# A change to a kernel

A Trainium2 kernel in raw Bass for eight cores. Each change is traced through the code before it is run; then its result is given, and at the end why.

## The inputs

The reference program's inputs, by name, type and shape, before any split over the cores:

~~~text
L0_attn_x: float32 [4, 4096, 1024]
L0_attn_qW: float32 [4, 256, 256]
L0_attn_qb: float32 [4, 256]
L0_attn_kW: float32 [4, 256, 256]
L0_attn_kb: float32 [4, 256]
L0_attn_vW: float32 [4, 256, 256]
L0_attn_vb: float32 [4, 256]
L0_attn_oW: float32 [4, 256, 256]
L0_attn_ob: float32 [4, 256]
L0_attn_J: float32 [1024]
L0_ffn_weight: float32 [1024, 1024]
L0_ffn_bias: float32 [1024]
L1_attn_Wq: float32 [1024, 1024]
L1_attn_bq: float32 [1024]
L1_attn_Wk: float32 [1024, 128]
L1_attn_bk: float32 [128]
L1_attn_Wv: float32 [1024, 128]
L1_attn_bv: float32 [128]
L1_attn_Wo: float32 [1024, 1024]
L1_attn_bo: float32 [1024]
L1_ffn_W_r: float32 [1024, 1024]
L1_ffn_W_k: float32 [1024, 1024]
L1_ffn_W_v: float32 [1024, 1024]
L1_ffn_mu_r: float32 [1024]
L1_ffn_mu_k: float32 [1024]
~~~

## The kernel

This version passes the check below. Parts that the changes do not touch are left out, as marked.

~~~python
import numpy as np
import ml_dtypes
import contextlib
import concourse.bass as bass
import concourse.mybir as mybir
from concourse.bass_utils import run_bass_kernel_spmd
F32 = mybir.dt.float32
BF16 = mybir.dt.bfloat16
F32R = mybir.dt.float32r
I32 = mybir.dt.int32
AF = mybir.ActivationFunctionType
ALU = mybir.AluOpType
AX = mybir.AxisListType
MAGIC = float(np.float32(1.5 * 2 ** 23))
D = 1024
SEQ = 4096
SPAN = 2176
NSL = SPAN // 128
QUAT_TAB = {
# ... lines 20 to 23 left out
}
BIAS_SGN = np.array([[1, -1, -1, -1], [1, 1, 1, -1], [1, -1, 1, 1], [1, 1, -1, 1]],
                    np.float32)
TILES = [(2048, 128), (0, 512), (512, 512), (1024, 512), (1536, 512)]
NT = len(TILES)
STEPS = [(T, c, s) for T, (a, w) in enumerate(TILES) for c in range(8) for s in range(32 * w // 512)]
NST = len(STEPS)
# ... lines 31 to 43 stand in the diff
    plan = {e: {} for e in ("pe", "dve", "act", "pool", "sp")}
    def put(e, it, *what):
        plan[e].setdefault(it, []).append(what)
    def chunk(T, j, o, z, b):
        put("pool", o, "xb", T, j)
        for i in range(8):
            put("pe", o + 2 * i, "o", T, j, i)
# ... lines 51 to 57 stand in the diff
        for i, f in enumerate((16, 18, 22, 24, 28, 30, 34, 36)):
            put("pe", b + f, "f", T, j, i)
        put("dve", b + 38, "z2", T, j)
# ... lines 61 to 81 stand in the diff
            chunk(T - 1, j, B + (12, 30, 50, 76)[j], B + (28, 46, 71, 92)[j], B + 108 + 32 * j)
            put("sp", B + 156 + 32 * j, "xld", T, j)
        put("sp", B + 92, "wld", T - 1, "f")
        put("sp", B + 241, "wld", T, "o")
    L = NT - 1
    B = BASE[L]
    put("pool", B + 100, "w1qkv")
    put("sp", B + 220, "x2", 4)
    for i in range(2):
        put("sp", B + 230, "x2", i)
    E = NST + 8
    put("sp", E, "wld", L, "f")
    put("sp", E + 1, "x2", 2)
# ... lines 95 to 97 left out
    def prep(i, at):
        for n, e in enumerate(at):
            put("pe", e, "pre", *i, n)
            put("dve" if n == 1 else "act", e + 0.5, "prev", *i, n)
    def last(j, o, z1, n1, q, z2, n2):
        put("pool", NST - 8 + 2 * j, "xb", L, j)
        for i in range(8):
            put("pe", o + 0.1 * i, "o", L, j, i)
# ... lines 106 to 112 stand in the diff
        for i in range(8):
            put("pe", q + 10.4 + 0.1 * i, "f", L, j, i)
        put("dve", z2, "z2", L, j)
        put("act", z2 + 3, "r2", L, j)
        put("dve", n2, "n2", L, j)
        put("sp", n2, "y2", L, j)
    last(0, E + 5, E + 8.6, E + 15.2, E + 24.2, E + 42.4, E + 54)
# ... lines 120 to 126 left out
    for j in range(4):
        e = E + 80 + 5 * j
        put("pe", e, "yt", L, j)
        put("act", e + 0.4, "yte", L, j)
        prep((3, j), [e + 0.5 + 0.45 * n for n in range(10)])
    for e in plan:
        plan[e] = {it: plan[e][it] for it in sorted(plan[e])}
# ... lines 134 to 160 left out
class Counts:
# ... lines 162 to 164 left out
    def handle(self, sem):
        if sem not in self.handles:
            self.handles[sem] = self.stack.enter_context(self.nc.semaphore("S_" + sem))
            self.n[sem] = 0
        return self.handles[sem]
    def up(self, sem, *key, by=1):
        h = self.handle(sem)
        self.n[sem] += by
        self.value[(sem,) + key] = self.n[sem]
        return h, by
    def at(self, sem, *key):
        if self.known and (sem,) + key not in self.known:
            raise KeyError((sem,) + key)
        return self.handle(sem), self.known.get((sem,) + key, 1)
def build_program(known):
    nc = bass.Bass("TRN2", target_bir_lowering=False)
    def din(name, shape, dt=F32):
        return nc.dram_tensor(name, shape, dt, kind="ExternalInput").ap()
    XF = din("XF", [D, SEQ])
    XST = din("XST", [SPAN, D])
    QW = din("QW", [4, 256, 256]); QB4 = din("QB4", [128, 8])
# ... lines 186 to 189 left out
    FW = din("FW", [D, D]); FB = din("FB", [1, D])
# ... lines 191 to 198 left out
    QD = nc.dram_tensor("QD", [8, 128, SPAN], BF16, kind="Internal").ap()
    WOD = nc.dram_tensor("WOD", [128, 8 * D], BF16, kind="Internal").ap()
    FWD = nc.dram_tensor("FWD", [128, 8 * D], BF16, kind="Internal").ap()
    OBD = nc.dram_tensor("OBD", [1, D], F32, kind="Internal").ap()
# ... lines 203 to 205 left out
    with (
        nc.sbuf_tensor("TY2", [128, 18496], F32) as TY2t,
        nc.sbuf_tensor("TY3", [128, 18944], F32) as TY3t,
        nc.sbuf_tensor("TE", [128, 20480], BF16) as TEt,
        nc.sbuf_tensor("TX", [128, 5120], F32) as TXt,
        nc.sbuf_tensor("BIASB", [128, 64], F32) as BIASB_t,
        nc.sbuf_tensor("SMALL", [128, 192], F32) as SMALL_t,
        nc.sbuf_tensor("IDB", [128, 128], BF16) as IDB_t,
        nc.psum_tensor("PALL", [128, 4096], F32) as PALL_t,
        stack,
        nc.Block() as block,
    ):
        C = Counts(nc, stack, known)
        up, at = C.up, C.at
        TY2 = TY2t.ap(); TY3 = TY3t.ap(); TE = TEt.ap(); TX = TXt.ap()
        BIASB = BIASB_t.ap(); SMALL = SMALL_t.ap(); PALL = PALL_t.ap(); IDB = IDB_t.ap()
        def bview(t, byte_off, cols):
            return t.bitcast(BF16)[:, byte_off // 2:byte_off // 2 + cols]
        def fview(t, byte_off, cols):
            return t.bitcast(F32)[:, byte_off // 4:byte_off // 4 + cols]
        def PB(b, a, n, dt=None):
            if dt is not None:
                return PALL.bitcast(dt)[:, 1024 * b + a: 1024 * b + a + n]
            return PALL[:, 512 * b + a: 512 * b + a + n]
# ... lines 230 to 235 left out
        def KTB(sgn, w, ih, half):
            a = (0 if sgn > 0 else 2048) + (w * 2 + ih) * 256 + half * 128
            return bview(TE, 24576, 4096)[:, a:a + 128]
        def QTB(sgn, w, ih, half):
            a = (0 if sgn > 0 else 2048) + (w * 2 + ih) * 256 + half * 128
            return bview(TE, 32768, 4096)[:, a:a + 128]
        VWB = bview(TE, 0, 8 * D)
        VPOS = bview(TY2, 61440, 2048)
        OPOS = bview(TY2, 57344, 2048)
        def OSTG(comp):
            return bview(TY2, 40960 + comp * 4096, 2048)
        VBST = fview(TY2, 36864, 1024)
        OBST = fview(TY2, 32768, 1024)
        OBROW = fview(TY2, 28672, 1024)
        def XA(p, c, a, n):
            if p == 0:
                return bview(TE, 16384, 4096)[:, c * 512 + a:c * 512 + a + n]
            return bview(TY3, 65536, 4096)[:, c * 512 + a:c * 512 + a + n]
        def SQ(h, j, n):
            return TX[:, h * 2048 + j * 512:h * 2048 + j * 512 + n]
        VBB = TX[:, 4096:5120]
        ONEF = TX[:, 0:128]
# ... lines 258 to 263 stand in the diff
        def QB(c, a, n, p0=0, np_=128):
            return TE[p0:p0 + np_, 16384 + c * 512 + a:16384 + c * 512 + a + n]
        def Z(j):
            return TX[:, (j % 4) * 1024:(j % 4 + 1) * 1024]
        FBB = TX[:, 4096:5120]
        def ATT(T, c):
            k = (8 * T + c - 8) % 10 * 512 if T else 4096 + 128 * c
            return bview(TY3, 65536, 5120)[:, k:k + TILES[T][1]]
        TQ = fview(TY2, 65792, 512)
        MQ = fview(TY2, 67840, 512)
        XD = bview(TY2, 69888, 1024)
        XDT = bview(TY2, 71936, 1024)
        def Y2O(T, j):
            return XD if T < NT - 1 else bview(TY2, 51200 + 2048 * j, 1024)
        def TEV(T):
            return "teva" if T == NT - 1 else "tev"
        FWB = bview(TY2, 34816, 8 * D)
        def WFF(T):
            return WB if T < NT - 1 else FWB
# ... lines 283 to 312 left out
        B1BB, EX, RL, DF, MF = (fview(TX, 4096 * k, D) for k in range(5))
        XK, SG, KA, AT1 = (bview(TY2, 65792 + 2048 * k, D) for k in range(4))
# ... lines 315 to 319 left out
            return bview(TY3, 71712 + 128 * hh, 512).rearrange("p (x c) -> p x c", c=256)[64 * hh:64 * hh + 64, :, 0:64]
        MU = fview(TY3, 72480, 16)
        def DEN(t, a, n):
            return SMALL[:, (t % 2) * 16 + a:(t % 2) * 16 + a + n]
        def NEGM(t, a, n):
            return SMALL[:, 32 + (t % 2) * 16 + a:32 + (t % 2) * 16 + a + n]
        UNITS = a_units()
# ... lines 327 to 332 stand in the diff
        pbank = {w: n % 4 for n, w in enumerate(PREP)}
        def part_of(i, j):
            return (0, TILES[q_tile(i)][1]) if j < 0 else (128 * j, 128)
        def readout(w):
            return ("yte",) + w[:2] if w[2] == "yt" else ("prevv" if w[2] == 1 else "prev",) + w
        CP = c_plan()
        tbank = {w: n % 2 for n, w in enumerate(w for w in CP["pe"] if w[0] in ("tp", "at", "xt"))}
        LASTB = (NT - 1, TILES[-1][1] // 128 - 1)
        def prev_chunk(T, j):
            if T == "w":
                return ("w", j - 1) if j else None
            if j:
                return (T, j - 1)
            return (T - 1, TILES[T - 1][1] // 128 - 1) if T else ("w", 7)
        @block.sync
        def _(y):
            y.dma_start(out=SMALL[:, 0:8], in_=JV).then_inc(*up("jload", by=16))
            y.dma_start(out=SMALL[:, 8:16], in_=KB4).then_inc(*up("kb4", by=16))
            y.dma_start(out=VBST, in_=VBI.broadcast_to([128, D])).then_inc(*up("vbst", by=16))
            y.dma_start(out=SMALL[:, 16:24], in_=QB4).then_inc(*up("qb4", by=16))
            y.dma_start(out=OBST, in_=OBI.broadcast_to([128, D])).then_inc(*up("obst", by=16))
            for comp in range(4):
                y.wait_ge(*at("ostg", comp))
# ... lines 356 to 397 stand in the diff
                        else:
                            y.wait_ge(*(at("omm", T, TILES[T][1] // 128 - 1, 1) if T < NT - 1 else at("pv", NST - 1)))
                            y.dma_start(out=WFF(T), in_=FWD).then_inc(*up("wld", T, which, by=16))
                    elif name == "xld":
                        T, j = k
# ... lines 403 to 409 stand in the diff
                        T, j = k
                        r0 = TILES[T][0] + 128 * j
                        y.wait_ge(*at("n2", T, j))
                        y.dma_start(out=Y2SP[r0:r0 + 128, :], in_=Y2O(T, j)).then_inc(*up("y2sp", T, j, by=16))
                    elif name == "x2":
                        i, = k
                        a, w = TILES[q_tile(i)]
                        y.wait_ge(*at("y2sp", q_tile(i), w // 128 - 1))
                        y.wait_ge(*at("sc", BASE[4] + (4 + i if i < 4 else 3) * SPP[4] - 1))
                        y.dma_start_transpose((bview(TY3, 24576 + 8192 * i, 4096) if i < 4 else XLAST
                                               ).rearrange("p (c n) -> p c n", n=w), Y2SP[a:a + w, :]
                                              ).then_inc(*up("x2_%d" % i, by=16))
            for n in range(NST):
                beside(n)
                T, c, s = STEPS[n]
                if s == SPP[T] - 1 and T + 1 < NT:
                    y.wait_ge(*at("sc", n))
                    q_load(T + 1, c)
            for it in BP["sp"]:
                if it >= NST:
                    beside(it)
            y.wait_ge(*at("y2sp", *LASTB))
            y.dma_start(out=B1BB, in_=B1O.broadcast_to([128, D])).then_inc(*up("b1o", by=16))
            y.dma_start(out=BAND, in_=BANDM).then_inc(*up("band", by=16))
            y.dma_start(out=MU[:, 0:8], in_=MUR).then_inc(*up("mu", by=16))
            y.dma_start(out=MU[:, 8:16], in_=MUK).then_inc(*up("mu", by=16))
            for name, t in CP["sp"]:
                y.wait_ge(*at("n4", t))
                y.dma_start(out=YOUT[128 * t:128 * t + 128, :], in_=Z4(t)).then_inc(*up("yout%d" % (t % 2), t, by=16))
            y.wait_ge(*at("yout0", NSL - 1))
            y.wait_ge(*at("yout1", NSL - 2))
        @block.gpsimd
        def _(g):
            def table(dst, W_ap, sem):
                g.dma_start(out=dst.rearrange("p (w h c) -> p w h c", h=2, c=256),
                            in_=W_ap.rearrange("w (h p) c -> p w h c", p=128)).then_inc(*up(sem, by=16))
            def x_load(i):
                src = XF[:, 512 * i:512 * i + 512].rearrange("(c p) n -> p c n", p=128)
# ... lines 448 to 454 stand in the diff
            table(bview(TE, 24576, 2048), KW, "kpos")
            x_load(0)
            table(VPOS, VW, "vpos")
            table(bview(TE, 32768, 2048), QW, "qpos")
            x_load(1)
            table(OPOS, OW, "opos")
            g.dma_start(out=IDB, in_=IDENT).then_inc(*up("idb", by=16))
            g.wait_ge(*at("obst"))
            for w in range(4):
                for ob in range(4):
                    d_, s_ = OBROW[0:1, ob * 256:(ob + 1) * 256], OBST[0:1, w * 256:(w + 1) * 256]
                    sgn = float(BIAS_SGN[ob, w])
                    if w == 0:
                        op = g.tensor_scalar(d_, s_, sgn, None, ALU.mult)
                    else:
                        if ob == 0:
                            g.wait_ge(*at("obw", w - 1))
                        op = g.tensor_tensor(d_, d_, s_, ALU.add if sgn > 0 else ALU.subtract)
                op.then_inc(*(up("obw", w) if w < 3 else up("obrow")))
            for i in range(2, 8):
                x_load(i)
            def weight(dst, W_ap, sem):
                g.dma_start(out=dst.rearrange("p (c n) -> p c n", c=8), in_=W_ap.rearrange("(c p) n -> p c n", p=128)
# ... lines 478 to 484 stand in the diff
                        g.tensor_tensor(Z(j), Z(j), OBB, ALU.add).then_inc(*up("xb", T, j))
                    elif name == "xf":
                        T, j = k
                        g.wait_ge(*at("fbb"))
                        g.wait_ge(*at("quant", T, j))
                        g.tensor_tensor(Z(j), Z(j), FBB, ALU.add).then_inc(*up("xf", T, j))
                    elif name == "w1qkv":
                        g.wait_ge(*at("sc", BASE[4] + 2 * SPP[4] - 1))
                        weight(W1QB, W1Q, "w1q")
                        g.wait_ge(*at("sc", BASE[4] + 3 * SPP[4] - 1))
                        weight(W1KB, W1K, "w1k")
                        weight(W1VB, W1V, "w1v")
                        g.dma_start(out=B1VB, in_=B1V.broadcast_to([128, 128])).then_inc(*up("b1v", by=16))
                    elif name == "w1o":
                        g.wait_ge(*at("omm", NT - 1, 3, 1))
                        weight(W1OB, W1O, "w1o")
                    elif name == "wk":
                        g.wait_ge(*at("pv", NST - 1))
                        g.wait_ge(*at("xb", NT - 1, 3))
                        weight(WKB, WKT, "wk")
                    else:
                        g.wait_ge(*at("fmm", NT - 1, 3, 1))
# ... lines 507 to 509 left out
            g.wait_ge(*at("y2sp", *LASTB))
# ... lines 511 to 513 left out
            for name, t, *k in CP["pool"]:
                if name == "resl":
# ... lines 516 to 519 left out
                    g.dma_start(out=Z3(t), in_=Y2SP[128 * t:128 * t + 128, :]).then_inc(*up("resl%d" % (t % 2), t, by=16))
                elif name == "res":
                    g.wait_ge(*at("b1o"))
                    g.wait_ge(*at("resl%d" % (t % 2), t))
                    g.tensor_tensor(Z3(t), Z3(t), B1BB, ALU.add).then_inc(*up("res", t))
# ... lines 525 to 547 left out
                elif name == "sq":
# ... lines 549 to 554 left out
                    g.tensor_tensor(KA[:, 512 * nh:512 * nh + 512], rl, rl, ALU.mult).then_inc(*up("sq2", t, nh))
                else:
                    g.wait_ge(*at("u", t, 0))
                    g.wait_ge(*at("u", t, 1))
                    g.tensor_tensor(Z4(t), Z4(t), X3(t), ALU.add).then_inc(*up("z4", t))
        @block.scalar
        def _(s):
            s.wait_ge(*at("jred"))
            s.activation(SMALL[:, 32:40], SMALL[:, 24:32], AF.Sin, accum_out=SMALL[:, 40:41]).then_inc(*up("sin"))
            for u, (kind, i, h) in enumerate(UNITS):
# ... lines 565 to 568 left out
                for j in range(4):
                    oc = h + 2 * j
                    s.wait_ge(*at("amm", u, j))
                    if j == 0:
                        s.wait_ge(*at("bias"))
                        if u >= 2:
                            before = [w for w in range(u) if UNITS[w][0] != "v" and UNITS[w][2] == h][-1]
                            s.wait_ge(*at("aev", before, 3))
                    s.activation(SQ(h, j, n), PB(4 * (u % 2) + j, 0, n), AF.Square,
                                 bias=BIASB[:, col + oc:col + oc + 1]).then_inc(*up("sq", u, j))
                s.wait_ge(*at("ssum", u))
                s.activation(SQ(h, 0, n), SQ(h, 0, n), AF.Ln, bias=1e-6).then_inc(*up("sqln", u))
                s.wait_ge(*at("sqln", u))
                s.activation(SQ(h, 0, n), SQ(h, 0, n), AF.Exp, scale=-0.5).then_inc(*up("rn", u))
            def rstd_b(name, T, j):
                base = 96 + 16 * j if name == "r1" else 160
                var = SMALL[:, base + 13:base + 14]
                s.wait_ge(*at(name + "v", T, j))
                s.activation(var, var, AF.Ln, bias=1e-5).then_inc(*up(name + "ln", T, j))
                s.wait_ge(*at(name + "ln", T, j))
# ... lines 589 to 594 stand in the diff
                    if name == "tev":
                        s.wait_ge(*at("tmm", T, j))
                        s.wait_ge(*at("fmm", *prev_chunk(T, j), 1))
                        s.activation(XDT, PB(4, 0, 1024, BF16), AF.Copy).then_inc(*up("teva", T, j))
                        continue
                    if name == "yte":
                        s.wait_ge(*at("yt", T, j))
# ... lines 602 to 605 left out
                        continue
# ... lines 607 to 613 left out
                    else:
                        dst, col = Q1(oc - 2, a, w), 30 + oc
                        if (T, j, oc) == PREP[2]:
                            s.wait_ge(*at("pvf", NT - 1, 7))
# ... lines 618 to 620 left out
            s.activation(ECOL, BIASB[:, 63:64], AF.Exp).then_inc(*up("ec"))
# ... lines 622 to 631 left out
            s.wait_ge(*at("y2sp", *LASTB))
            for name, t, *k in CP["act"]:
                if name == "ex":
                    p, = k
                    s.wait_ge(*at("mx", t, p))
                    for hh in (0, 1):
# ... lines 638 to 640 left out
                        op = s.activation(PX(t, p)[:, hh * 384:hh * 384 + 384], PB(2 * (p % 2) + hh, 0, 384), AF.Exp,
                                          bias=NEGM(t, c, 1), scale=1.0, accum_out=DEN(t, 8 * hh + p, 1))
# ... lines 643 to 670 left out
                elif name == "sg1":
                    s.wait_ge(*at("sga", t, 0))
                    s.wait_ge(*at("sga", t, 1))
                    s.activation(EX, EX, AF.Ln, bias=1.0).then_inc(*up("sg1", t))
                elif name == "sg2":
# ... lines 676 to 679 left out
                    s.activation(SG, EX, AF.Exp, scale=-1.0).then_inc(*up("sg2", t))
# ... lines 681 to 686 left out
                else:
# ... lines 688 to 690 left out
                    s.activation(var, var, AF.Ln, bias=1e-5).then_inc(*up(name + "ln", t))
                    s.wait_ge(*at(name + "ln", t))
                    s.activation(var, var, AF.Exp, scale=-0.5).then_inc(*up(name, t))
        @block.vector
        def _(v):
            def chain(op):
                op.then_inc(*up("dv", C.n.get("dv", 0)))
                v.wait_ge(C.handle("dv"), C.n["dv"])
# ... lines 699 to 706 left out
            v.tensor_scalar(bview(TE, 28672, 2048), bview(TE, 24576, 2048), -1.0, None, ALU.mult).then_inc(*up("kneg"))
            def bias_cols(col, src):
                for w in range(4):
                    for ob in range(4):
                        d_ = BIASB[:, col + 2 * ob:col + 2 * ob + 2]
                        s_ = SMALL[:, src + 2 * w:src + 2 * w + 2]
                        sgn = float(BIAS_SGN[ob, w])
# ... lines 714 to 723 left out
            bias_cols(0, 16).then_inc(*up("bias"))
            v.wait_ge(*at("vbst"))
            for w in range(4):
                for ob in range(4):
                    d_, s_ = VBB[:, ob * 256:(ob + 1) * 256], VBST[:, w * 256:(w + 1) * 256]
                    sgn = float(BIAS_SGN[ob, w])
# ... lines 730 to 735 left out
            v.tensor_scalar(BIASB[:, 63:64], PB(4, 0, 1), 0.1 / 1024.0, None, ALU.mult).then_inc(*up("cv"))
            def big_weight(dst, pos, comp):
                for ob in range(4):
                    w_idx, sgn = QUAT_TAB[(ob, comp)]
# ... lines 740 to 747 left out
            v.tensor_scalar(bview(TE, 36864, 2048), bview(TE, 32768, 2048), -1.0, None, ALU.mult).then_inc(*up("qneg"))
            for u, (kind, i, h) in enumerate(UNITS):
                if kind == "v":
                    for j in range(4):
# ... lines 752 to 757 left out
                        if sub == 14 and j == 0:
                            v.wait_ge(*at("obd"))
                        v.wait_ge(*at("amm", u, j))
                        v.tensor_tensor(VB(sub, a, 512), PB(4 * (u % 2) + j, 0, 512), VBB[:, a:a + 512], ALU.add
                                        ).then_inc(*up("aev", u, j))
# ... lines 763 to 766 left out
                    continue
                n = 512 if kind == "k" else TILES[q_tile(i)][1]
                col = 8 if kind == "k" else 0
                v.wait_ge(*at("sq", u, 1))
                v.tensor_tensor(SQ(h, 0, n), SQ(h, 0, n), SQ(h, 1, n), ALU.add).then_inc(*up("s01", u))
                v.wait_ge(*at("sq", u, 3))
                v.tensor_tensor(SQ(h, 2, n), SQ(h, 2, n), SQ(h, 3, n), ALU.add).then_inc(*up("s23", u))
                v.wait_ge(*at("s01", u))
                v.wait_ge(*at("s23", u))
# ... lines 776 to 803 stand in the diff
                    chain(v.tensor_tensor(TQ.rearrange("p (b w) -> p b w", w=32), zh, rb, ALU.mult))
                    chain(v.tensor_scalar(MQ.bitcast(I32), TQ.bitcast(I32), 0x7F800000, None, ALU.bitwise_and))
                    chain(v.tensor_scalar(MQ, MQ, 1.0, 1.5 * 2 ** 20, ALU.max, ALU.mult))
                    chain(v.tensor_tensor(TQ, TQ, MQ, ALU.add))
                    chain(v.tensor_tensor(TQ, TQ, MQ, ALU.subtract))
                    op = v.tensor_tensor(XD[:, nh * 512:nh * 512 + 512].rearrange("p (b w) -> p b w", w=32),
# ... lines 810 to 817 stand in the diff
                    if nh == 0:
                        v.wait_ge(*at(*base_ready))
                    v.wait_ge(*at(mm, T, j, nh))
                    v.tensor_tensor(zh, PB(4 + nh, 0, 512), zh, ALU.add).then_inc(*up(name, T, j, nh))
                for nh in range(2):
                    v.wait_ge(*at(name, T, j, nh))
                    op = v.bn_stats(SMALL[:, base + 6 * nh:base + 6 * nh + 6], Z(j)[:, nh * 512:nh * 512 + 512])
                chain(op)
# ... lines 826 to 845 stand in the diff
                        v.wait_ge(*at("r1", T, j))
                        v.tensor_scalar(Z(j), Z(j), SMALL[:, 108 + 16 * j:109 + 16 * j],
                                        SMALL[:, 109 + 16 * j:110 + 16 * j], ALU.subtract, ALU.mult
                                        ).then_inc(*up("n1", T, j))
                    elif name == "z2":
                        add_stats("z2", j, T, "fmm", 160, ("xf", T, j))
                    elif name == "prev":
# ... lines 853 to 861 left out
                        v.tensor_tensor(V1(1 + 4 * T + x // 128, w // 128).rearrange("p (c d) -> p c d", d=128),
                                        PB(pbank[(T, j, 1)], 0, w).rearrange("p (c d) -> p c d", d=128),
                                        B1VB.unsqueeze(1).broadcast_to([128, w // 128, 128]), ALU.add
                                        ).then_inc(*up("prevv", T, j, 1))
                    elif name == "n2":
                        v.wait_ge(*at("r2", T, j))
                        if T < NT - 1 and j + 1 < TILES[T][1] // 128:
                            v.wait_ge(*at("tmm", T, j + 1))
                        elif T < NT - 1 and j:
                            v.wait_ge(*at("y2sp", T, j - 1))
                        v.tensor_scalar(Y2O(T, j), Z(j), SMALL[:, 172:173], SMALL[:, 173:174], ALU.subtract, ALU.mult
                                        ).then_inc(*up("n2", T, j))
            def att_out(T, c):
# ... lines 875 to 880 left out
                v.tensor_scalar(NM, PB(6, 0, w), ECOL, None, ALU.mult).then_inc(*up("pvn", T, c))
                if w == 512:
                    v.tensor_scalar(DN[:, 0:256], PB(7, 0, 256), ECOL, None, ALU.mult).then_inc(*up("pvf", T, c))
                    v.wait_ge(*at("pvf", T, c))
                    v.reciprocal(DN[:, 0:256], DN[:, 0:256]).then_inc(*up("rcp", T, c))
# ... lines 886 to 903 left out
                v.tensor_tensor(ATT(T, c)[:, 0:w], NM, DN, ALU.mult).then_inc(*up("att", T, c))
# ... lines 905 to 914 left out
            v.wait_ge(*at("y2sp", *LASTB))
            NA_FIRST = 0 if HALF_AT["na"][0] < HALF_AT["na"][1] else 1
            for name, t, *k in CP["dve"]:
                if name == "mx":
# ... lines 919 to 923 left out
                    v.tensor_reduce(NEGM(t, 2 * p, 2), s_, AX.X, ALU.max, negate=True).then_inc(*up("mx", t, p))
# ... lines 925 to 944 left out
                elif name == "z3":
# ... lines 946 to 949 left out
                    v.tensor_tensor(zh, PB(6 + nh, 0, 512), zh, ALU.add).then_inc(*up("z3", t, nh))
# ... lines 951 to 972 left out
                elif name == "u":
# ... lines 974 to 978 left out
                    v.tensor_tensor(Z4(t)[:, nh * 512:nh * 512 + 512], PB(6 + nh, 0, 512), SG[:, nh * 512:nh * 512 + 512],
                                    ALU.mult).then_inc(*up("u", t, nh))
# ... lines 981 to 985 left out
        def _(t):
# ... lines 987 to 989 left out
            for u, (kind, i, h) in enumerate(UNITS):
# ... lines 991 to 1001 left out
                for j in range(4):
                    if u >= 2:
                        t.wait_ge(*at("aev", u - 2, j))
                    dst = PB(4 * (u % 2) + j, 0, n)
                    for ic in range(8):
# ... lines 1007 to 1009 left out
                        else:
                            w_idx, sgn = QUAT_TAB[(j, ic // 2)]
# ... lines 1012 to 1014 left out
                    op.then_inc(*up("amm", u, j))
# ... lines 1016 to 1065 left out
            bank = {4: ("aev", NU - 1, 0), 5: ("aev", NU - 1, 1)}
            def free(b):
                if bank[b]:
                    t.wait_ge(*at(*bank[b]))
            def product(name, T, j, i, lhs, weight, done):
                nh = i // 4
                if i % 4 == 0:
                    free(4 + nh)
                for ic in (2 * (i % 4), 2 * (i % 4) + 1):
                    op = t.matmul(PB(4 + nh, 0, 512), lhs(ic), weight[:, ic * D + nh * 512:ic * D + nh * 512 + 512],
                                  start=(ic == 0), stop=(ic == 7))
                if i % 4 == 3:
                    op.then_inc(*up(name, T, j, nh))
# ... lines 1079 to 1085 stand in the diff
                        product("omm", T, j, part[0], lambda ic: ATT(T, ic)[:, 128 * j:128 * j + 128],
                                WB, "z1")
# ... lines 1088 to 1098 stand in the diff
                        t.wait_ge(*at(*readout(PREP[n - 4])))
                        for c in range(8):
                            op = t.transpose(PB(pbank[PREP[n]], c * 128, 128, BF16), Y2O(T, j)[:, c * 128:c * 128 + 128],
                                             IDB)
                        op.then_inc(*up("yt", T, j))
                    elif name == "pre":
                        oc, = part
                        n = PREP.index((T, j, oc))
                        if oc == 0:
                            t.wait_ge(*(at("x2_%d" % T) if j < 0 else at("yte", NT - 1, j)))
# ... lines 1109 to 1116 left out
                        for x in range(0, w, 128 if oc == 1 else w):
                            for ic in range(8):
# ... lines 1119 to 1126 left out
                    else:
                        if part[0] == 0:
                            t.wait_ge(*at("wld", T, "f"))
                            t.wait_ge(*at(TEV(T), T, j))
                        product("fmm", T, j, part[0], lambda ic: XDT[:, 128 * ic:128 * ic + 128], WFF(T), "z2")
            t.wait_ge(*at("aev", NU - 2, 3))
            for n in range(NST + 8):
                if n < NST:
                    scores(n)
                if n == 1:
                    t.wait_ge(*at("aev", NU - 1, 3))
# ... lines 1138 to 1143 left out
            t.wait_ge(*at("y2sp", *LASTB))
# ... lines 1145 to 1157 left out
            for name, t_, *k in CP["pe"]:
# ... lines 1159 to 1181 left out
                elif name == "tp":
                    p, = k
                    b_ = 4 + tbank[("tp", t_, p)]
# ... lines 1185 to 1202 left out
                elif name in ("at", "xt"):
                    b_ = 4 + tbank[(name, t_)]
                    src = ATM1 if name == "at" else X3(t_)
# ... lines 1206 to 1246 left out
def make_inputs(core, inp):
    b = core // 2
    half = core % 2
# ... lines 1250 to 1301 left out
~~~

## The check

Each version is built for the chip and then run in the instruction-level simulator with its race detector on. The run must end, and the outputs must be finite and agree with the reference within bounds. A version can fail by a data race, a semaphore race, a deadlock, NaN or inf, wrong values, a read of memory that it has not written, or a refusal by the build. The simulator fills memory that was never written with NaN and refuses most reads of bytes that still belong to an earlier tile. The race detector takes semaphore waits and drains, with what follows from them, as order. Queue order serves between TensorE's matmuls and transposes, except in the row-tile case below; on another engine it does not order a compute instruction's write after an earlier compute instruction's read, whatever the distance. It also counts as data races, when nothing orders them, two engines on one PSUM bank and 32-partition quadrant, reads included; two matmuls from different row tiles of one tiling mode into one bank and quadrant; and two Pool instructions in which different Q7 cores both read or both write the same 16 partitions, the cores being counted from each operand's start partition. A wait on an engine's compute instruction covers its earlier compute instructions. Most reads of SBUF or PSUM bytes last written under another tensor's name are refused, padding included.

## Change 1, to the kernel above

~~~diff
--- before.py
+++ after.py
@@ -31,13 +31,21 @@
 SPP = [32 * w // 512 for a, w in TILES]
 BASE = [sum(8 * SPP[t] for t in range(T)) for T in range(NT + 1)]
 RING = 6
+QA = (0, 4)
+QB_TILES = (1, 2, 3)
+QP_START = (18, 96, 174)
+QP = [(i, h, j, QP_START[n] + 32 * h + 8 * j) for n, i in enumerate(QB_TILES) for h in (0, 1) for j in range(4)]
+W_AT = (20, 44, 68, 100, 124, 148, 178, 202)
+def w_bank(k):
+    busy = [n for n, q in enumerate(QP) if q[3] <= W_AT[k] + 16 < q[3] + 8]
+    return 5 - busy[0] % 2 if busy else 4
 def q_tile(i):
     return (i + 1) % NT
 def a_units():
     out = []
     for i in range(8):
         out += [("k", i, 0), ("k", i, 1), ("v", i, 0), ("v", i, 1)]
-        if i < NT:
+        if i in QA:
             out += [("q", i, 0), ("q", i, 1)]
     return out
 def b_plan():
@@ -51,7 +59,8 @@
         put("dve", z, "z1", T, j)
         put("act", z + 5, "r1", T, j)
         put("dve", z + 7, "n1", T, j)
-        put("dve", b, "quant", T, j)
+        put("dve", b, "quant", T, j, 0)
+        put("dve", b, "quant", T, j, 1)
         put("pool", b + 8, "xf", T, j)
         put("pe", b + 12, "t", T, j)
         put("dve", b + 13, "tev", T, j)
@@ -61,21 +70,37 @@
         put("act", b + 42, "r2", T, j)
         put("dve", b + 45, "n2", T, j)
         put("sp", b + 45, "y2", T, j)
+    put("pool", 0, "qw")
+    put("pool", 0.1, "qx", 1)
+    put("dve", 12, "qneg2")
+    for n, (i, h, j, at_) in enumerate(QP):
+        for x in range(4):
+            put("pe", at_ + 2 * x, "qp", i, h, j, x)
+        put("dve", at_ + 8, "qu", i, h, j)
+        put("pool", at_ + 9, "qs", i, h, j)
+        if j == 3:
+            put("act", at_ + 22, "qr", i, h)
+            put("dve", at_ + 24, "qm", i, h)
+            put("sp", at_ + 25, "qst", i, h)
+            if h == 1 and i < QB_TILES[-1]:
+                put("pool", at_ + 8, "qx", i + 1)
     for k in range(8):
-        b = BASE[1] + 6 + 16 * k
-        put("dve", b, "quant", "w", k)
-        put("pe", b + 12, "t", "w", k)
-        put("dve", b + 13, "tev", "w", k)
-        put("sp", max(b - 60, 0), "fw", k)
-    B = BASE[1] + 134
-    put("sp", B, "fwst")
-    put("sp", B + 2, "wld", 0, "o")
-    put("sp", B, "xld", 0, 0)
-    chunk(0, 0, B + 28, B + 44, B + 66)
-    put("sp", B + 44, "wld", 0, "f")
-    put("sp", B + 105, "wld", 1, "o")
+        put("dve", W_AT[k], "quant", "w", k, 0)
+        put("dve", W_AT[k] + 8, "quant", "w", k, 1)
+        put("pe", W_AT[k] + 16, "t", "w", k)
+        put("dve", W_AT[k] + 17, "tev", "w", k)
+        put("sp", max(W_AT[k] - 24, 0), "fw", k)
+        put("sp", W_AT[k] + 18, "fwst", k)
+    B = BASE[1]
+    put("sp", B + 174, "wld", 0, "o")
+    put("sp", B + 174, "xld", 0, 0)
+    put("sp", B + 190, "fbb")
+    put("sp", B + 192, "obb")
+    chunk(0, 0, B + 186, B + 202, B + 211)
+    put("sp", B + 203, "wld", 0, "f")
+    put("sp", B + 249, "wld", 1, "o")
     for j in range(4):
-        put("sp", B + 113 if j == 0 else B, "xld", 1, j)
+        put("sp", B + 254 if j == 0 else B + 200, "xld", 1, j)
     for T in range(2, NT):
         B = BASE[T]
         for j in range(4):
@@ -106,7 +131,8 @@
         put("dve", z1, "z1", L, j)
         put("act", z1 + 2.6, "r1", L, j)
         put("dve", n1, "n1", L, j)
-        put("dve", q, "quant", L, j)
+        put("dve", q, "quant", L, j, 0)
+        put("dve", q, "quant", L, j, 1)
         put("pool", q + 8, "xf", L, j)
         put("pe", q + 8.6, "t", L, j)
         put("act", q + 9.2, "tev", L, j)
@@ -258,6 +284,14 @@
         def QS(h, j, n):
             return bview(TY2, 65792 + h * 4096, 2048)[:, j * 512:j * 512 + n]
         WB = bview(TE, 0, 8 * D)
+        def QTB2(sgn, w, ih, half):
+            a = (0 if sgn > 0 else 2048) + (w * 2 + ih) * 256 + half * 128
+            return bview(TE, 0, 4096)[:, a:a + 128]
+        XQ = bview(TE, 8192, 4096)
+        QSTG = bview(TE, 28672, 2048)
+        def QU(j):
+            return TX[:, 2048 + 512 * j:2560 + 512 * j]
+        QSUM, QMUL = TX[:, 4096:4608], TX[:, 4608:5120]
         def EXPS(m):
             return bview(TE, 16384, RING * 1024)[:, (m % RING) * 1024:(m % RING + 1) * 1024]
         OBB = fview(TE, 28672, 1024)
@@ -327,6 +361,7 @@
         NU = len(UNITS)
         UIDX = {u: i for i, u in enumerate(UNITS)}
         BP = b_plan()
+        QP_BANK = {q[:3]: n % 2 for n, q in enumerate(QP)}
         PREP = [(i, -1, oc) for i in (4, 0, 1, 2) for oc in range(10)]
         for j in range(4):
             PREP += [(NT - 1, j, "yt")] + [(3, j, oc) for oc in range(10)]
@@ -356,42 +391,54 @@
                 y.dma_start(out=WOD[:, comp * 2048:(comp + 1) * 2048], in_=OSTG(comp)).then_inc(*up("wost", by=16))
             y.wait_ge(*at("obrow"))
             y.dma_start(out=OBD, in_=OBROW[0:1, :]).then_inc(*up("obd", by=16))
-            for i in range(NT):
+            def q_store(i, h, stage):
                 a, w = TILES[q_tile(i)]
+                y.dma_start(out=QD[h:8:2, :, a:a + w].rearrange("c p w -> p c w"),
+                            in_=stage.rearrange("p (c w) -> p c w", w=512)[:, :, 0:w]).then_inc(*up("qst%d" % h, i, by=16))
+            for i in QA:
                 for h in range(2):
                     y.wait_ge(*at("aev", UIDX[("q", i, h)], 3))
-                    y.dma_start(out=QD[h:8:2, :, a:a + w].rearrange("c p w -> p c w"),
-                                in_=bview(TY2, 65792 + h * 4096, 2048).rearrange("p (c w) -> p c w", w=512)[:, :, 0:w]
-                                ).then_inc(*up("qst%d" % h, i, by=16))
+                    q_store(i, h, bview(TY2, 65792 + h * 4096, 2048))
             def q_load(T, c):
                 a, w = TILES[T]
+                if T >= 2:
+                    y.wait_ge(*at("qst%d" % (c % 2), T - 1))
                 y.dma_start(out=QB(c, 0, w), in_=QD[c, :, a:a + w]).then_inc(*up("ql%d" % c, T, by=16))
-            y.wait_ge(*at("qst0", NT - 1))
-            y.wait_ge(*at("qst1", NT - 1))
+            y.wait_ge(*at("qst0", QA[-1]))
+            y.wait_ge(*at("qst1", QA[-1]))
             for c in range(8):
                 q_load(0, c)
             for dst, src_ap in ((BIASB[:, 32:40], B1Q), (BIASB[:, 40:41], B1K)):
                 y.dma_start(out=dst, in_=src_ap).then_inc(*up("b1", by=16))
-            y.wait_ge(*at("obd"))
-            y.wait_ge(*at("aev", UIDX[("k", 7, 1)], 3))
-            y.dma_start(out=OBB, in_=OBD.broadcast_to([128, D])).then_inc(*up("obb", by=16))
             y.wait_ge(*at("aev", NU - 1, 3))
-            y.dma_start(out=FBB, in_=FB.broadcast_to([128, D])).then_inc(*up("fbb", by=16))
             def beside(it):
                 for name, *k in BP["sp"].get(it, ()):
                     if name == "fw":
-                        if k[0] >= 4:
-                            y.wait_ge(*at("quant", "w", k[0] - 4))
-                        y.dma_start(out=Z(k[0]), in_=FW[128 * k[0]:128 * k[0] + 128, :]
-                                    ).then_inc(*up("zl%d" % (k[0] % 4), "w", k[0], by=16))
+                        if k[0] >= 2:
+                            y.wait_ge(*at("quant", "w", k[0] - 2))
+                        y.dma_start(out=Z(k[0] % 2), in_=FW[128 * k[0]:128 * k[0] + 128, :]
+                                    ).then_inc(*up("zl%d" % (k[0] % 2), "w", k[0], by=16))
                     elif name == "fwst":
-                        y.wait_ge(*at("tev", "w", 7))
-                        y.dma_start(out=FWD, in_=WB).then_inc(*up("fwst", by=16))
+                        y.wait_ge(*at("tev", "w", k[0]))
+                        y.dma_start(out=FWD.rearrange("p (c o) -> p c o", o=D)[:, :, 128 * k[0]:128 * k[0] + 128],
+                                    in_=XDT.rearrange("p (c o) -> p c o", o=128)).then_inc(*up("fwst", k[0], by=16))
+                    elif name == "qst":
+                        y.wait_ge(*at("qm", *k))
+                        q_store(*k, QSTG)
+                    elif name == "obb":
+                        y.wait_ge(*at("obd"))
+                        y.wait_ge(*at("qst1", QB_TILES[-1]))
+                        y.wait_ge(*at("qst0", QB_TILES[-1]))
+                        y.dma_start(out=OBB, in_=OBD.broadcast_to([128, D])).then_inc(*up("obb", by=16))
+                    elif name == "fbb":
+                        y.wait_ge(*at("qm", QB_TILES[-1], 1))
+                        y.dma_start(out=FBB, in_=FB.broadcast_to([128, D])).then_inc(*up("fbb", by=16))
                     elif name == "wld":
                         T, which = k
-                        y.wait_ge(*at("fwst"))
+                        y.wait_ge(*at("fwst", 7))
                         if which == "o":
                             y.wait_ge(*at("wost"))
+                            y.wait_ge(*at("qp", QB_TILES[-1], 1, 3))
                             if T:
                                 y.wait_ge(*at("fmm", T - 1, TILES[T - 1][1] // 128 - 1, 1))
                             y.dma_start(out=WB, in_=WOD).then_inc(*up("wld", T, which, by=16))
@@ -403,7 +450,7 @@
                         if T > 1 or T == 1 and j == 0:
                             y.wait_ge(*at("y2sp", T - 1, j))
                         else:
-                            y.wait_ge(*at("quant", "w", 4 + j))
+                            y.wait_ge(*(at("quant", "w", 7) if j < 2 else at("qm", QB_TILES[-1], 1)))
                         r0 = TILES[T][0] + 128 * j
                         y.dma_start(out=Z(j), in_=XST[r0:r0 + 128, :]).then_inc(*up("zl%d" % j, T, j, by=16))
                     elif name == "y2":
@@ -448,7 +495,7 @@
                 dst = (bview(TE, 16384, 4096) if i % 2 == 0 else bview(TY3, 65536, 4096)
                        ).rearrange("p (c n) -> p c n", n=512)
                 if i >= 2:
-                    kind = ("q" if i - 2 < NT else "v", i - 2, 1)
+                    kind = ("q" if i - 2 in QA else "v", i - 2, 1)
                     g.wait_ge(*at("amm", UIDX[kind], 3))
                 for c in range(0, 8, 4):
                     g.dma_start(out=dst[:, c:c + 4, :], in_=src[:, c:c + 4, :]).then_inc(*up("x%d" % (i % 2), i, by=16))
@@ -478,7 +525,29 @@
                             ).then_inc(*up(sem, by=16))
             def beside(it):
                 for name, *k in BP["pool"].get(it, ()):
-                    if name == "xb":
+                    if name == "qw":
+                        g.wait_ge(*at("amm", NU - 1, 3))
+                        table(bview(TE, 0, 2048), QW, "qpos2")
+                    elif name == "qx":
+                        i, = k
+                        if i > QB_TILES[0]:
+                            g.wait_ge(*at("qp", i - 1, 1, 3))
+                        g.dma_start(out=XQ.rearrange("p (c n) -> p c n", n=512), in_=XF[:, 512 * i:512 * i + 512
+                                    ].rearrange("(c p) n -> p c n", p=128)).then_inc(*up("xq", i, by=16))
+                    elif name == "qs":
+                        i, h, j = k
+                        g.wait_ge(*at("qu", i, h, j))
+                        if j == 0:
+                            if (i, h) != (QB_TILES[0], 0):
+                                g.wait_ge(*at("qm", *((i, 0) if h else (i - 1, 1))))
+                            g.tensor_tensor(QSUM, QU(0), QU(0), ALU.mult).then_inc(*up("qs", i, h, 0))
+                        else:
+                            g.tensor_tensor(QMUL, QU(j), QU(j), ALU.mult).then_inc(*up("qsm", i, h, j))
+                            g.wait_ge(*at("qsm", i, h, j))
+                            g.wait_ge(*at("qs", i, h, j - 1))
+                            g.tensor_tensor(QSUM, QSUM, QMUL, ALU.add).then_inc(*up("qs", i, h, j))
+                            g.wait_ge(*at("qs", i, h, j))
+                    elif name == "xb":
                         T, j = k
                         g.wait_ge(*at("obb"))
                         g.wait_ge(*at("zl%d" % j, T, j))
@@ -589,6 +658,12 @@
                 s.activation(var, var, AF.Exp, scale=-0.5).then_inc(*up(name, T, j))
             def beside(it):
                 for name, T, j, *k in BP["act"].get(it, ()):
+                    if name == "qr":
+                        s.wait_ge(*at("qs", T, j, 3))
+                        s.activation(QSUM, QSUM, AF.Ln, bias=1e-6).then_inc(*up("qln", T, j))
+                        s.wait_ge(*at("qln", T, j))
+                        s.activation(QSUM, QSUM, AF.Exp, scale=-0.5).then_inc(*up("qr", T, j))
+                        continue
                     if name in ("r1", "r2"):
                         rstd_b(name, T, j)
                         continue
@@ -776,28 +851,29 @@
                 v.tensor_tensor(SQ(h, 0, n), SQ(h, 0, n), SQ(h, 2, n), ALU.add).then_inc(*up("ssum", u))
                 v.wait_ge(*at("rn", u))
                 if kind == "q" and i:
-                    v.wait_ge(*at("qst%d" % h, i - 1))
+                    v.wait_ge(*at("qst%d" % h, QA[0]))
                 for j in range(4):
                     oc = h + 2 * j
                     dst = KB(oc, 512 * i, n) if kind == "k" else QS(h, j, n)
                     v.scalar_tensor_tensor(dst, PB(4 * (u % 2) + j, 0, n), BIASB[:, col + oc:col + oc + 1], SQ(h, 0, n),
                                            ALU.add, ALU.mult).then_inc(*up("aev", u, j))
-            def quant(T, j):
-                z = Z(j)
+            def quant(T, j, part):
+                z = Z(j % 2 if T == "w" else j)
                 bmax, scl, rec = SMALL[:, 0:32], SMALL[:, 32:64], SMALL[:, 64:96]
-                if T == "w":
-                    v.wait_ge(*at("zl%d" % (j % 4), "w", j))
-                else:
-                    v.wait_ge(*at("n1", T, j))
-                if prev_chunk(T, j):
-                    v.wait_ge(*at("tmm", *prev_chunk(T, j)))
-                if T != "w" and (T and j == 0 or T < NT - 1 and j > 1):
-                    v.wait_ge(*at("y2sp", *((T, j - 2) if j else prev_chunk(T, j))))
-                chain(v.tensor_reduce(bmax, z.rearrange("p (b w) -> p b w", w=32), AX.X, ALU.max,
-                                      apply_absolute_value=True))
-                chain(v.tensor_scalar(scl, bmax, 1.0 / 7.5, 1e-30, ALU.mult, ALU.max))
-                chain(v.reciprocal(rec, scl))
-                for nh in range(2):
+                if part == 0:
+                    if T == "w":
+                        v.wait_ge(*at("zl%d" % (j % 2), "w", j))
+                    else:
+                        v.wait_ge(*at("n1", T, j))
+                    if prev_chunk(T, j):
+                        v.wait_ge(*at("tmm", *prev_chunk(T, j)))
+                    if T != "w" and (T and j == 0 or T < NT - 1 and j > 1):
+                        v.wait_ge(*at("y2sp", *((T, j - 2) if j else prev_chunk(T, j))))
+                    chain(v.tensor_reduce(bmax, z.rearrange("p (b w) -> p b w", w=32), AX.X, ALU.max,
+                                          apply_absolute_value=True))
+                    chain(v.tensor_scalar(scl, bmax, 1.0 / 7.5, 1e-30, ALU.mult, ALU.max))
+                    chain(v.reciprocal(rec, scl))
+                for nh in (part,):
                     rb = rec[:, nh * 16:nh * 16 + 16].unsqueeze(2).broadcast_to([128, 16, 32])
                     sb = scl[:, nh * 16:nh * 16 + 16].unsqueeze(2).broadcast_to([128, 16, 32])
                     zh = z[:, nh * 512:nh * 512 + 512].rearrange("p (b w) -> p b w", w=32)
@@ -810,8 +886,9 @@
                                          TQ.rearrange("p (b w) -> p b w", w=32), sb, ALU.mult)
                     if nh == 0:
                         chain(op)
-                op.then_inc(*up("quant", T, j))
-                v.wait_ge(*at("quant", T, j))
+                    else:
+                        op.then_inc(*up("quant", T, j))
+                        v.wait_ge(*at("quant", T, j))
             def add_stats(name, j, T, mm, base, base_ready):
                 for nh in range(2):
                     zh = Z(j)[:, nh * 512:nh * 512 + 512]
@@ -826,20 +903,35 @@
                 v.bn_aggr(SMALL[:, base + 12:base + 14], SMALL[:, base:base + 12]
                           ).then_inc(*up("r1v" if name == "z1" else "r2v", T, j))
             def beside(it):
-                for name, T, j, *k in BP["dve"].get(it, ()):
-                    if name == "quant":
-                        quant(T, j)
+                for name, *k in BP["dve"].get(it, ()):
+                    if name == "qneg2":
+                        v.wait_ge(*at("qpos2"))
+                        v.tensor_scalar(bview(TE, 4096, 2048), bview(TE, 0, 2048), -1.0, None, ALU.mult
+                                        ).then_inc(*up("qneg2"))
+                        continue
+                    T, j, *k = k
+                    if name == "qu":
+                        x, = k
+                        v.wait_ge(*at("qp", T, j, x))
+                        v.tensor_scalar(QU(x), PB(4 + QP_BANK[(T, j, x)], 0, 512), BIASB[:, j + 2 * x:j + 2 * x + 1], None,
+                                        ALU.add).then_inc(*up("qu", T, j, x))
+                    elif name == "qm":
+                        v.wait_ge(*at("qr", T, j))
+                        if (T, j) != (QB_TILES[0], 0):
+                            v.wait_ge(*(at("qst0", T) if j else at("qst1", T - 1)))
+                        for x in range(4):
+                            op = v.tensor_tensor(QSTG[:, 512 * x:512 * x + 512], QU(x), QSUM, ALU.mult)
+                        op.then_inc(*up("qm", T, j))
+                        v.wait_ge(*at("qm", T, j))
+                    elif name == "quant":
+                        quant(T, j, *k)
                     elif name == "tev":
                         v.wait_ge(*at("tmm", T, j))
-                        src = PB(4, 0, 1024, BF16)
-                        if T == "w":
-                            v.tensor_copy(WB.rearrange("p (c o) -> p c o", o=D)[:, :, j * 128:j * 128 + 128],
-                                          src.rearrange("p (c o) -> p c o", o=128)).then_inc(*up("tev", T, j))
-                        else:
-                            p = prev_chunk(T, j)
-                            if p[0] != "w":
-                                v.wait_ge(*at("fmm", *p, 1))
-                            v.tensor_copy(XDT, src).then_inc(*up("tev", T, j))
+                        src = PB(w_bank(j) if T == "w" else 4, 0, 1024, BF16)
+                        p = prev_chunk(T, j)
+                        if p:
+                            v.wait_ge(*(at("fwst", p[1]) if p[0] == "w" else at("fmm", *p, 1)))
+                        v.tensor_copy(XDT, src).then_inc(*up("tev", T, j))
                     elif name == "z1":
                         add_stats("z1", j, T, "omm", 96 + 16 * j, ("xb", T, j))
                     elif name == "n1":
@@ -1079,7 +1171,21 @@
                     bank[4 + nh] = (done, T, j, nh)
             def beside(it):
                 for name, T, j, *part in BP["pe"].get(it, ()):
-                    if name == "o":
+                    if name == "qp":
+                        x, piece = part
+                        b_ = 4 + QP_BANK[(T, j, x)]
+                        if piece == 0:
+                            free(b_)
+                            t.wait_ge(*at("qneg2"))
+                            t.wait_ge(*at("xq", T))
+                        for ic in (2 * piece, 2 * piece + 1):
+                            w_idx, sgn = QUAT_TAB[(x, ic // 2)]
+                            op = t.matmul(PB(b_, 0, 512), QTB2(sgn, w_idx, ic % 2, j), XQ[:, 512 * ic:512 * ic + 512],
+                                          start=(ic == 0), stop=(ic == 7))
+                        if piece == 3:
+                            op.then_inc(*up("qp", T, j, x))
+                            bank[b_] = ("qu", T, j, x)
+                    elif name == "o":
                         if part[0] == 0:
                             t.wait_ge(*at("wld", T, "o"))
                             t.wait_ge(*at("att", T, 7))
@@ -1088,11 +1194,12 @@
                     elif name == "t":
                         t.wait_ge(*at("quant", T, j))
                         t.wait_ge(*at("idb"))
-                        free(4)
+                        b_ = w_bank(j) if T == "w" else 4
+                        free(b_)
                         for c in range(8):
-                            op = t.transpose(PB(4, c * 128, 128, BF16), XD[:, c * 128:c * 128 + 128], IDB)
+                            op = t.transpose(PB(b_, c * 128, 128, BF16), XD[:, c * 128:c * 128 + 128], IDB)
                         op.then_inc(*up("tmm", T, j))
-                        bank[4] = (TEV(T), T, j)
+                        bank[b_] = (TEV(T), T, j)
                     elif name == "yt":
                         n = PREP.index((T, j, "yt"))
                         t.wait_ge(*at("n2", T, j))
~~~

### Trace

1. Hunks in order.
   - Constants: `QA = (0, 4)` stays in phase A. `QB_TILES` 1, 2, 3 move to phase B through `QP`. `w_bank` picks bank 4 or 5 for the weight transposes.
   - `b_plan`: `quant` becomes two parts. New entries are `qw`, `qx`, `qneg2`, `qp`, `qu`, `qs`, `qr`, `qm`, `qst`, `obb`, `fbb`, and the `fw`, `fwst`, `wld` and `xld` times move. The last-tile `quant` is split too.
   - Views: `QTB2` and `XQ` in TE bytes 0..16384, `QSTG` at TE 28672, `QU(j)` in TX columns 2048..4096, `QSUM`/`QMUL` in TX 4096..5120.
   - `QP_BANK`: banks 4 and 5 alternating.
   - Sync: `q_store`, a `qst` wait in `q_load`, per-chunk `fwst`, late `obb`/`fbb`, two Z slots for the weight rows.
   - Pool: `x_load` wait kind, `qw`, `qx`, `qs`. ACT: `qr`. DVE: `qst` wait on `QA[0]`, split `quant`, `qneg2`, `qu`, `qm`, `tev` into XDT. PE: `qp`, and `t` into `w_bank`.

2. TE space. EXPS runs from byte 16384 for 6*2048 = 12288 bytes, to 28672. QSTG takes 28672..32768, the same bytes as OBB. QB starts at element 16384, which is byte 32768. QTB2 is 8192 bytes and XQ 8192 more, ending at 16384. Does WB arrive while these are in use? `wld 0 o` now has `y.wait_ge(*at("qp", QB_TILES[-1], 1, 3))`, and WB is no longer the transpose target. No overlap remains there.

3. Does OBB land on a live QSTG? `obb` waits `qst1` and `qst0` of tile 3. With `BASE[1]` = 8*8 = 64 it stands at 256, after the last `qst` at 230 + 25 = 255. Pool `xb` at 250 waits `obb`, and the last `qs` is at 239, so no cycle arises. `fbb` waits `qm(3,1)` before replacing QSUM/QMUL.

4. Staging TY2 65792 is reused by TQ, MQ, XD and XDT. The sync queue waits `qst0`/`qst1` for `QA[-1]` = 4 before any `fw` load, and `quant` part 0 waits `zl`, so the stores have finished before `quant` writes there. `q_store` for unit 4 follows `aev`, which follows `qst%d` of unit 0, so those increments do not overlap either.

5. `q_load(2, 0)` is issued at n = 64 + 31 = 95 and waits `qst0` for i = 1; that store is planned at 42 + 25 = 67. The c = 1 load at 127 waits `qst1`, planned at 99. QSTG itself: `qm(1,1)` waits `qst0(1)`, and `qm(2,0)` waits `qst1(1)`. Single buffering of QSTG is protected.

6. PSUM. `W_AT[0] + 16` = 36 falls in the `QP` slot at 34 (n = 2, bank 4), so the transpose takes bank 5. The next `qp` (n = 3, at 42) takes bank 5 and runs `free(5)`, which waits `tev("w", 0)` through `bank[b_]`. The first `qp` at 18 frees bank 4 through `aev` of the last unit. Accumulation groups stay in their own banks.

7. Weight rows. `fw` k = 2 at 44 waits `quant("w", 0)`, finished at 28; k = 3 at 76 waits k = 1, finished at 52; k = 7 at 178 waits k = 5, finished at 156. `tev` waits the previous `fwst` before writing XDT, and `fwst` waits `tev`. Z(0), Z(1) are TX 0..2048, apart from QU.

8. First write of QU(0), `qu(1, 0, 0)` at 18 + 8 = 26. The columns were SQ(1, ...) in phase A, read by DVE. `qu` waits `qp`, and the PE has `t.wait_ge(*at("aev", NU - 2, 3))` before its steps, which covers those reads. This first use is ordered.

9. Is QU reused safely from h = 0 to h = 1? Run tile 1.
   - h = 0: slots at 18, 26, 34, 42. `qu` x = 0..3 at 26, 34, 42, 50; `qs` on Pool at 27, 35, 43, 51; `qr` at 42 + 22 = 64; `qm(1,0)` at 42 + 24 = 66.
   - h = 1: the first slot is 18 + 32 = 50, so `qu(1,1,0)` is at 58.
   
   `QU(j)` is `TX[:, 2048 + 512 * j:2560 + 512 * j]` and carries no h. So `qu(1,1,0)` at 58 writes the same 512 columns that `qm(1,0)` at 66 still has to read, and `plan[e]` is sorted by step.

10. Does any wait hold `qu(1,1,0)` back? Its only one is `v.wait_ge(*at("qp", T, j, x))`. The `qp` piece 0 waits `free(b_)`, which is an earlier `qu` or `tev` on DVE, then `qneg2` (DVE) and `xq(1)` (a DMA issued by Pool at 0.1). None of these follows a Pool `qs`. Pool's `qs(1,1,0)` does wait `qm(1,0)`, but that guards QSUM on the Pool side only.

11. Which accesses collide? Pool's `g.tensor_tensor(QSUM, QU(0), QU(0), ALU.mult)` for (1,0,0) at 27 reads QU(0), and DVE overwrites it at 58. The first carrier of Pool's progress back to DVE is `qs(1,0,3)` → ACT `qr(1,0)` at 64 → DVE `qm(1,0)` at 66, which is after the write. Being some 31 steps apart supplies no order: the overview in the Trainium skill says engines run in parallel and synchronize only through semaphores. The step loops of DVE and Pool are partly left out, but the printed waits of this write carry no Pool increment. So a Pool read and a DVE write are unordered.

12. Beyond the race, `qm(1,0)` for x = 0 multiplies h = 1 data by the h = 0 norm, so `QD` for tile 1, h = 0, component 0 is also wrong. For x = 1, both `qm(1,0)` and `qu(1,1,1)` stand at 66, with `qm` put first, so only x = 0 is hit. Going from tile 1 to tile 2, `qu(2,0,0)` at 104 follows `qm(1,1)` at 98; that crossing is ordered. Tiles 2 and 3 repeat the h = 0 to h = 1 fault.

13. Remaining places. `qx(2)` stands at 74 + 8 = 82 and waits `qp(1,1,3)` before refilling XQ. `quant` part 1 at 28 reuses `rec` and `scl`, with `att_out` at 25 and `qu` at 26 between, which do not touch them; the three producers were chained. Pool operands are all SBUF, and `qu` reads a single PSUM tensor on DVE; both are legal.

14. Ranking. The QU(0) overwrite exists on every schedule. The unordered Pool read against the DVE write is met while the run is under way; the wrong Q values would appear only when outputs are compared. The forecast is a data race on TX columns 2048..2560 at `qu(1, 1, 0)`.

Verdict before the run: it fails with a data race (chance of passing: 4 in 100).

### Result

The version failed with a data race.

~~~text
RaceCondition: Single-core race (core 0)
WRITE(TX) without proper synchronization with prior op READ(TX) which is Pool instruction #44, but this WRITE is only synchronized with Pool instructions through #29.
Prior Instruction I-431 :  PL TensorTensor out=[dt.float32@TX_set+4096:[[5120, 128], [1, 512]]] in=[dt.float32@TX_set+2048:[[5120, 128], [1, 512]], dt.float32@TX_set+2048:[[5120, 128], [1, 512]]] op=AluOpType.mult  update:S[S_qs]++1
Current Instruction I-7223 : DVE TensorScalarPtr out=[dt.float32@TX_set+2048:[[5120, 128], [1, 512]]] in=[dt.float32@PALL_set+2048:[[4096, 128], [1, 512]], dt.float32@BIASB_set+1:[[64, 128], [1, 1]]] op0=AluOpType.add reverse0=False op1=AluOpType.bypass reverse1=False apply_transpose=False is_tensor_scalar_addr=False is_scalar_tensor_tensor=False is_tensor_tensor_scan=False negate_second_output=False  update:S[S_qu]++1
~~~

## Trying a fix

Steps 9 to 12 found it: I-431 is Pool's `qs` reading `QU(0)` at TX+2048 as Pool #44, and I-7223 is DVE's `qu`, ordered only through Pool #29. A repair must place `qm(i,0)`, with `qr` before it, ahead of `qu(i,1,0)`.

~~~diff
--- before.py
+++ after.py
@@ -80,6 +80,6 @@
         put("pool", at_ + 9, "qs", i, h, j)
         if j == 3:
-            put("act", at_ + 22, "qr", i, h)
-            put("dve", at_ + 24, "qm", i, h)
+            put("act", at_ + 13, "qr", i, h)
+            put("dve", at_ + 15, "qm", i, h)
             put("sp", at_ + 25, "qst", i, h)
             if h == 1 and i < QB_TILES[-1]:
~~~

For tile 1, `qm(1,0)` moves to 57 and `qu(1,1,0)` stays at 58. DVE then holds Pool's squares through `qr`, and its own reads through the closing wait on `qm`. The new risk is a wait cycle, since `qr` now follows the last `qu` by five steps and `qm` follows `qr` by two, the spacing of `z1`, `r1` and `n1`. Left-out waits or a hidden second fault remain possible, but a pass is likelier. Chance of passing: 80 in 100.

The patched version deadlocked.

~~~text
DeadlockException: Deadlock detected!
simulate(): machine quiescent with 5 timeline(s) still parked — deadlock:
  Core 0: SP waits for an instruction of its own.
  Core 0: SP is stuck at I-187 (EventSemaphore, just before kernel.py:455): S_y2sp (Sem136) is 0 and must be >= 16. SP I-193 (DMACopy, kernel.py:460) would add 16, but comes 6 instructions after this wait, on the same engine; 16 more instructions would add to it.
  Core 0: PE is stuck at I-16655 (EventSemaphore, just before kernel.py:1167): S_z1 (Sem247) is 2 and must be >= 3. DVE I-7709 (TensorTensor, kernel.py:898) would add 1, but comes 2 instructions after I-7707, where DVE is stuck; 31 more instructions would add to it.
[cut]
~~~

### A second try, on top of the first

The run shows the first fault gone: DVE has passed the write I-7223 and is stuck at I-7707, so a deadlock that the race hid now shows. The message, cut at its end, has SP waiting for `S_y2sp` 16, which its own later I-193 adds. `BASE[1]` is 64. `chunk(0, 0, ...)` has b = 64 + 211 = 275, so its `y2` stands at 320. `xld` 1, 0 stands at 64 + 254 = 318 and waits `y2sp(0, 0)`, whose DMA SP reaches only at 320. Before the change these were 309 and 311. The line with `B + 254` set it off; PE's missing `S_z1` likely follows from the unloaded Z(0). A repair that moves that `xld` must put it after 320 and before `xb(1, 0)` at 332; moving it leaves the chunk's compute steps alone.

~~~diff
--- before.py
+++ after.py
@@ -101,5 +101,5 @@
     put("sp", B + 249, "wld", 1, "o")
     for j in range(4):
-        put("sp", B + 254 if j == 0 else B + 200, "xld", 1, j)
+        put("sp", B + 258 if j == 0 else B + 200, "xld", 1, j)
     for T in range(2, NT):
         B = BASE[T]
~~~

`xld` 1, 0 moves to 322, so SP issues the store of chunk (0, 0) at 320 before it waits for it, and the load precedes `xb(1, 0)` at 332. The other `xld` of tiles 2 to 4 stand three steps after their `y2`. `wld` 1, `o` at 313 follows the last `fmm` at 311. No memory use changes. A later fault in a left-out part or wrong values may still show, though the printed orders hold. Chance of passing: 83 in 100.

The patched version passed the check.

The check passes with both patches. The first run had already got past the race, and the second hunk ended the deadlock; the patched version was not run on a chip. This cures both faults. Two claims are too strong. "must place": a separate buffer per half would serve too. "before `xb(1, 0)` at 332": `xb` waits `zl0`, so the load need not stand before step 332. It must follow `y2` on sync and precede every sync wait that depends on that `xb`.

## Why change 1 failed

The rule is the check's: engines are ordered by semaphore waits and what follows from them, and distance in steps is not a wait. The overview in the Trainium skill agrees that engines synchronize only through semaphores. Before the change these tiles were computed in phase A, in `SQ(h, j, n)`, with columns of its own for each half, and ACT waited `aev` of the earlier unit with the same h before it wrote them again.

A chip is harmed too: DVE's own order lets `qm(1,0)` scale h = 1 data.

The second fault falls under another rule: a queue issues in program order, so a wait on it cannot be met by a DMA that the same queue issues later. The plan's numbers alone kept `y2` ahead of `xld`.

The trace in hindsight. The forecast was right. Steps 9 to 11 decided it: `QU` shared by both halves, 58 before 66, and no wait on Pool in between.

Step 14 is false in "the wrong Q values would appear only when outputs are compared". Past the race, sync stops on a store that it issues itself two steps later, as the first try's run shows, so no outputs would be compared. Step 1 noted that the `xld` times move, yet no step set them against `y2`.

Step 12's second fault, `qm(1,0)` using h = 1 data, is gone in the patched version, since 57 precedes 58. Step 11 touched left-out step loops but rested on printed waits.

To carry over. When planned steps move work between engines and a scratch buffer is reused by the next half, compare the step of its last reader with that of the next first write, and find the wait that carries the other engine's reads. Check also that no queue waits on a DMA which it issues itself at a later step.
